# A change to a kernel

A Trainium2 kernel in raw Bass. Each change is traced through the code before it is run; then its result is given, and at the end why.

## The inputs

From the reference program:

~~~python
kernel_name = 'mk_lm_tower_d1_tok_ids256_r4_a9478b'
~~~

The reference program's inputs, by name, type and shape:

~~~text
x: int32 [128, 128]
L0_tok_emb_table: float32 [25001, 64]
L0_tok_geo_table: float32 [25001, 64]
L0_tok_visit_table: float32 [25001, 24]
L0_tok_w_item: float32 [64, 64]
L0_tok_b_item: float32 [64]
L0_tok_w_geo: float32 [64, 64]
L0_tok_b_geo: float32 [64]
L0_tok_w_visit: float32 [24, 64]
L0_tok_b_visit: float32 [64]
L0_tok_w_fuse: float32 [192, 64]
L0_tok_b_fuse: float32 [64]
L0_tok_ln_gamma: float32 [64]
L0_tok_ln_beta: float32 [64]
L0_attn_Wq: float32 [64, 64]
L0_attn_bq: float32 [64]
L0_attn_Wk: float32 [64, 64]
L0_attn_bk: float32 [64]
L0_attn_Wv: float32 [64, 64]
L0_attn_bv: float32 [64]
L0_attn_Wo: float32 [64, 64]
L0_attn_bo: float32 [64]
L0_ffn_attention_mask: float32 [8, 1, 1, 1024]
L0_ffn_wr: float32 [64, 1]
L0_ffn_br: float32 [1]
L0_ffn_w1: float32 [64, 256]
L0_ffn_b1: float32 [256]
L0_ffn_w2: float32 [256, 64]
L0_ffn_b2: float32 [64]
~~~

## The kernel

This version passes the check below. Parts that the changes do not touch are left out, as marked.

~~~python
from contextlib import ExitStack
import concourse.bass as bass
from concourse import mybir
F32 = mybir.dt.float32
F32R = mybir.dt.float32r
BF16 = mybir.dt.bfloat16
I32 = mybir.dt.int32
ALU = mybir.AluOpType
ACT = mybir.ActivationFunctionType
AX = mybir.AxisListType.X
P = 128
D = 64
VD = 24
FEAT = 2 * D + VD
HEADS = 4
HD = D // HEADS
HID = 4 * D
GB = 4
NG = P // GB
GT = GB * P
KEEP = P // 2 - 1
LN_EPS = 1e-5
SCALE = HD ** -0.5
# ... lines 24 to 26 left out
PARTS = ((0, TAIL), (TAIL, P))
DVE_SUMS = ((0, 16), (16, 8), (24, 16), (40, 8), (48, 8), (56, 8), (TAIL, 8), (P - GB, GB))
POOL_SUMS = ((64, 8), (72, 8), (80, 8), (88, 8), (96, 8), (104, 8), (TAIL + 8, 4))
ACT_SCALES = (2, 5)
# ... lines 31 to 37 stand in the diff
    ("b_ig", 1), ("b_vi", 1), ("b_fu", 1), ("b_q", 1), ("b_k", 1), ("b_1", 2), ("lo_row", 1),
]
COL, _at = {}, 0
for _n, _c in _COLS:
# ... lines 42 to 48 stand in the diff
            return ctx.enter_context(nc.sbuf_tensor(name, shape, dt))
        def sem(name):
# ... lines 51 to 61 stand in the diff
        ident_bf = sb("ident_bf", [P, P], BF16)
        ones_r = sb("ones_r", [P, P], F32R)
        g_tenth = sb("g_tenth", [P, D])
        b_tenth = sb("b_tenth", [P, D])
        bq_lo = sb("bq_lo", [P, 1])
# ... lines 67 to 70 left out
        Y = sb("Y", [P, P, D])
        W = sb("W", [P, P])
        idx = [sb(f"idx{p}", [P, GB], I32) for p in range(2)]
        G = [sb(f"G{p}", [P, GB, FEAT]) for p in range(2)]
        gv = sb("gv", [P, GB, VD])
        ig_in = sb("ig_in", [P, GT])
        vi_in = sb("vi_in", [P, P])
        cat = sb("cat", [P, GT])
# ... lines 79 to 82 left out
        rs1, rs2, rs3 = (sb(f"rs{n}", [P, GB]) for n in (1, 2, 3))
        minus_half = sb("minus_half", [P, GB])
        t1 = sb("t1", [P, GB, D])
# ... lines 86 to 93 stand in the diff
        k_pair = [sb(f"k_pair{p}", [P, 2, GT], F32R) for p in range(2)]
        k_bd = sb("k_bd", [P, GB, HEADS, P], F32R)
        k_hi = [sb(f"k_hi{p}", [P, GT], F32R) for p in range(2)]
        k_lo = [sb(f"k_lo{p}", [P, GT], F32R) for p in range(2)]
        V = [sb(f"V{p}", [P, GB, HEADS, HD + 1]) for p in range(2)]
        neg_max = sb("neg_max", [P, P])
        max_t = sb("max_t", [GB * HEADS, P], F32R)
        max_row = sb("max_row", [P, GB, HEADS * P], F32R)
        prob = sb("prob", [P, GB, HEADS, P])
        rsum = sb("rsum", [P, GB, HEADS])
# ... lines 104 to 111 stand in the diff
        left = sb("left", [P, P])
        top = sb("top", [P, 8])
        over = sb("over", [P, P])
        equal = sb("equal", [P, P])
        order = sb("order", [P, P])
# ... lines 117 to 123 stand in the diff
        zeros_ready = sem("zeros_ready")
        bd_zeros_ready = sem("bd_zeros_ready")
        ids_ready = sem("ids_ready")
# ... lines 127 to 129 left out
        S = {n: sem(n) for n in (
            "idx_ready", "gv_ready", "gt_ready", "vt_ready", "gt_out", "vt_out", "ig_ready",
            "vi_ready",
# ... lines 133 to 144 stand in the diff
            sem(n) for n in ("wT_ready", "vector_step", "coefT_ready", "cT_ready", "coef_ready"))
        scaled, summed, pool_scaled, pool_summed = (
            sem(n) for n in ("scaled", "summed", "pool_scaled", "pool_summed"))
# ... lines 148 to 150 left out
        def wait(eng, name, per, g, k=None, alone=False):
            k = per if k is None else k
            if type(g) is int:
                if g < 0:
                    return
                if g >= NG:
                    g, k = NG - 1, per
            eng.wait_ge(S[name], g * per + k)
            if alone and type(g) is not int:
                eng.sem_inc(passed, 1)
        def ends(eng, name, per, g, k=None, alone=False):
            if type(g) is int:
                wait(eng, name, per, g, k, alone)
        def on(g):
            return type(g) is not int or 0 <= g < NG
        def of(tile, g):
            return tile[:, bass.ds(g * GB, GB)]
        def pipeline(eng, step, ahead=2):
# ... lines 169 to 173 left out
                    step(t * 2 + (FIRST + odd), odd, t + FIRST // 2)
            for i in range(FIRST + 2 * turns, NG + 2):
# ... lines 176 to 183 stand in the diff
        @block.sync
        def _(sp):
            sp.dma_start(ids_sb[:, :], ids).then_inc(ids_in, 16)
            sp.dma_start(wt[:, :], packed).then_inc(consts_in, 16)
            sp.wait_ge(zeros_ready, 4)
            sp.wait_ge(bd_zeros_ready, 1)
            def step(i, odd, half):
                b, c = i + 1, i
                if on(c):
                    wait(sp, "max_t_ready", 1, c)
                    wait(sp, "st_ready", GB, c - 1)
                    sp.dma_start(max_row[0:1, :, :].rearrange("p b (h q) -> p (b h) q", h=HEADS
                                                              ).bitcast(F32),
                                 max_t[:, :].bitcast(F32)).then_inc(S["max_row_in"], 16)
                if on(b):
                    wait(sp, "kh_ready", 1, b)
                    wait(sp, "s_ready", GB, b - 1)
                    for h in range(HEADS):
                        rows = slice(32 * h, 32 * h + 32)
                        sp.dma_start(k_bd[rows, :, h, :].bitcast(F32),
                                     k_hi[1 - odd][rows, :].rearrange("p (b k) -> p b k", b=GB
                                                                      ).bitcast(F32)
                                     ).then_inc(S["k_bd_in"], 16)
                    wait(sp, "st_ready", GB, b - 2)
                    for pair in range(2):
                        rows = slice(64 * pair, 64 * pair + 64)
# ... lines 210 to 212 left out
                    wait(sp, "qs_ready", 1, b)
                    for h in range(HEADS):
                        rows = slice(32 * h, 32 * h + 32)
# ... lines 216 to 221 left out
                    wait(sp, "kl_ready", 1, b)
                    for pair in range(2):
                        rows = slice(64 * pair, 64 * pair + 64)
# ... lines 225 to 228 left out
            def store(first, count):
                sp.dma_start(out[first:first + count, :, :].rearrange("b t d -> t b d"),
                             R[:, first:first + count, :]).then_inc(stored, 16)
# ... lines 232 to 243 left out
        def _(pool):
            def fetch(g, par):
                pool.tensor_copy(idx[par][:, :], of(idx_all, g)).then_inc(S["idx_ready"], 1)
                wait(pool, "idx_ready", 1, g, alone=True)
                wait(pool, "gt_ready", 1, g - 2, alone=True)
                wait(pool, "gv_ready", 1, g - 2, alone=True)
                wait(pool, "u_ready", 1, g - 2, alone=True)
# ... lines 251 to 255 left out
            def rstd(mv, rs, src, dst, g):
                wait(pool, src, 1, g, alone=True)
                pool.tensor_scalar(rs[:, :], mv[:, :, 1], LN_EPS, None, ALU.add
                                   ).then_inc(S[dst], 1)
                wait(pool, dst, 2, g, 1, alone=True)
                pool.tensor_tensor(rs[:, :], rs[:, :], minus_half[:, :], ALU.pow
                                   ).then_inc(S[dst], 1)
            def visit(g, par, g_half):
                pool.wait_ge(gathered[par], g_half * 64 + 64)
                wait(pool, "vt_ready", 1, g - 1, alone=True)
# ... lines 266 to 273 left out
            for p in range(2):
                last = pool.memset(V[p][:, :, :, HD:HD + 1], 1.0)
            last.then_inc(zeros_ready, 1)
# ... lines 277 to 279 left out
            def add_routed(n):
                first, count = POOL_SUMS[n]
                part = slice(first, first + count)
# ... lines 283 to 288 left out
            def step(i, odd, half):
# ... lines 290 to 294 left out
                if on(d):
                    wait(pool, "x3_ready", 1, d, alone=True)
                    wait(pool, "w_ready", 1, d - 1, alone=True)
                    pool.tensor_tensor(xw[:, :, :], x3[:, :, :],
                                       w["wr"].unsqueeze(1).to_broadcast([P, GB, D]), ALU.mult
                                       ).then_inc(S["xw_ready"], 1)
                    pool.tensor_tensor(of(R, d), of(R, d), x3[:, :, :], ALU.add
                                       ).then_inc(S["r_ready"], 1)
                if on(a):
                    wait(pool, "h1_ready", 1, a - 1, alone=True)
# ... lines 305 to 308 left out
                    wait(pool, "u0_ready", 1, a, alone=True)
# ... lines 310 to 313 left out
                if on(a):
                    rstd(mv1, rs1, "mv1_ready", "rs1_ready", a)
                    wait(pool, "rs1_ready", 2, a, alone=True)
# ... lines 317 to 320 left out
                if type(i) is int and i >= NG - 1:
                    pool.wait_ge(coef_ready, 1)
                    wait(pool, "y_ready", 1, TAIL // GB - 1)
                    last = len(POOL_SUMS) - 1
# ... lines 325 to 331 left out
        def _(act):
            def scale_routed(n):
                act.wait_ge(coef_ready, 1)
                wait(act, "y_ready", 1, TAIL // GB - 1)
                first, count = DVE_SUMS[n]
                for q in range(first, first + count):
                    last = act.activation(Y[:, q, :], Y[:, q, :], ACT.Copy, scale=coef[:, q:q + 1])
                last.then_inc(act_scaled, 1)
# ... lines 340 to 346 left out
            def step(i, odd, half):
                a, b, c, e, d = i + 2, i + 1, i, i - 1, i - 2
                if on(a):
                    wait(act, "gt_ready", 1, a)
                    act.activation(ig_in[:, :], bank[4][:, :], ACT.Copy).then_inc(S["gt_out"], 1)
                    wait(act, "vt_ready", 1, a)
                    act.activation(vi_in[0:GB * VD, :], bank[5][0:GB * VD, 0:P], ACT.Copy
                                   ).then_inc(S["vt_out"], 1)
                    wait(act, "ig_ready", 1, a)
                    act.activation(cat[:, :], bank[6][:, :], ACT.Gelu, bias=w["b_ig"]
                                   ).then_inc(S["cat_ready"], 1)
                    wait(act, "vi_ready", 1, a)
                    act.activation(catv[:, :], bank[7][:, 0:2 * P], ACT.Gelu, bias=w["b_vi"]
                                   ).then_inc(S["catv_ready"], 1)
                if on(a):
                    wait(act, "fu_ready", 1, a)
                    ends(act, "ft_ready", 1, a - 1)
                    act.activation(fused[:, :], bank[6][:, 0:2 * P], ACT.Gelu, bias=w["b_fu"]
                                   ).then_inc(S["fused_ready"], 1)
# ... lines 366 to 403 stand in the diff
                        wait(act, "st_ready", GB, c, s + 1)
                        act.activation(prob[:, s, :, :].rearrange("p h q -> p (h q)"),
                                       bank[s][:, :], ACT.Exp, scale=SCALE
                                       ).then_inc(S["prob_ready"], 1)
                    if s == 0 and on(e) and not late(i):
# ... lines 409 to 411 left out
        def _(dve):
            dve.wait_ge(ids_in, 16)
            dve.tensor_scalar(idx_all[:, :], ids_sb[:, :], 0, 25000, ALU.max, ALU.min
                              ).then_inc(ids_ready, 1)
            dve.tensor_scalar(valid[:, :], ids_sb[:, :], 0, None, ALU.not_equal
# ... lines 417 to 433 stand in the diff
            dve.tensor_copy(wo_part[:, 1, :], wo_rest[:, 0, :]).then_inc(vector_step, 1)
            dve.wait_ge(vector_step, 3)
            dve.tensor_tensor(wo_rest[:, 1, :], wo_rest[:, 0, :], wo_part[:, 1, :], ALU.subtract
# ... lines 437 to 439 left out
            for tile in q_bd:
                dve.memset(tile[:, :, :, :, :].bitcast(F32), 0.0)
            dve.memset(k_bd[:, :, :, :].bitcast(F32), 0.0).then_inc(bd_zeros_ready, 1)
# ... lines 443 to 445 left out
            def stats(src, st, done, g):
                for b in range(GB):
                    last = dve.bn_stats(st[:, b, :], src(b))
                last.then_inc(S[done], 1)
            def moments(st, mv, st_done, mv_done, g):
                wait(dve, st_done, 1, g, alone=True)
                for b in range(GB):
                    last = dve.bn_aggr(mv[:, b, :], st[:, b, :])
                last.then_inc(S[mv_done], 1)
            def normalize(dst, src, mv, rs, done, g):
                for b in range(GB):
# ... lines 457 to 468 stand in the diff
            n = [setup_steps]
            def done(ins):
# ... lines 471 to 473 left out
            def take_weights(part):
                rows = slice(0, PARTS[part][1] - PARTS[part][0])
                dve.wait_ge(wT_ready, part + 1)
                done(dve.tensor_scalar(wt_rank[rows, :], bank[4 * (1 - part)][rows, 0:P],
                                       w["br"][rows, :], None, ALU.add))
            def rounds(part, r0, r1):
                rows = slice(0, PARTS[part][1] - PARTS[part][0])
                for r in range(r0, r1):
                    src = left if r else wt_rank
                    done(dve.max(top[rows, :], src[rows, :]))
                    done(dve.match_replace(left[rows, :], top[rows, :], src[rows, :], LOWEST))
            def select(part):
                rows = slice(0, PARTS[part][1] - PARTS[part][0])
# ... lines 487 to 500 left out
            def take_coef(part):
                dve.wait_ge(cT_ready, part + 1)
                first, end = PARTS[part]
                dve.tensor_copy(coef[:, first:end], bank[4][:, 0:end - first]
                                ).then_inc(coef_ready, 1)
                dve.wait_ge(coef_ready, part + 1)
            def add_routed(n):
                first, count = DVE_SUMS[n]
                part = slice(first, first + count)
                if n in ACT_SCALES:
                    dve.wait_ge(act_scaled, ACT_SCALES.index(n) + 1)
                else:
                    dve.tensor_tensor(Y[:, part, :], Y[:, part, :],
                                      coef[:, part].unsqueeze(2).to_broadcast([P, count, D]),
                                      ALU.mult).then_inc(scaled, 1)
                    dve.wait_ge(scaled, n + 1 - sum(m < n for m in ACT_SCALES))
                dve.tensor_tensor(R[:, part, :], R[:, part, :], Y[:, part, :], ALU.add
                                  ).then_inc(summed, 1)
# ... lines 519 to 525 stand in the diff
                for s in seqs:
                    wait(dve, "s_ready", GB, c, s + 1)
                    dve.tensor_reduce(neg_max[:, HEADS * s:HEADS * s + HEADS],
                                      bank[s][:, :].rearrange("p (h k) -> p h k", h=HEADS),
                                      AX, ALU.max, negate=True).then_inc(S["max_ready"], 1)
            def step(i, odd, half):
                a, b, c, e, d = i + 2, i + 1, i, i - 1, i - 2
                if on(d):
                    wait(dve, "wo_ready", 1, d)
                    dve.tensor_tensor(of(R, d), of(R, d),
                                      wo_bank(d)[:, 0:GB * D].rearrange("p (b d) -> p b d", b=GB),
                                      ALU.add).then_inc(S["h2_ready"], 1)
                if on(b):
                    moments(st2, mv2, "st2_ready", "mv2_ready", b)
                if on(d):
                    wait(dve, "h2_ready", 1, d, alone=True)
                    stats(kept(d), st3, "st3_ready", d)
                if on(c):
                    maxima(c, (0,))
                if on(d):
                    moments(st3, mv3, "st3_ready", "mv3_ready", d)
                if on(c):
                    maxima(c, (1,))
                if type(i) is int and i == NG - 2:
# ... lines 550 to 560 stand in the diff
                    add_routed(1 if i == NG else 4)
# ... lines 562 to 572 stand in the diff
                    wait(dve, "pv_ready", 1, e)
                    dve.reciprocal(rsum[:, :, :], pv[:, :, :, HD]).then_inc(S["rsum_ready"], 1)
                    wait(dve, "rsum_ready", 1, e)
                    ends(dve, "ot_ready", 1, e - 1)
                    dve.tensor_tensor(
                        o[:, :, 0:D].rearrange("p b (h d) -> p b h d", h=HEADS), pv[:, :, :, 0:HD],
                        rsum[:, :, :].unsqueeze(3).to_broadcast([P, GB, HEADS, HD]), ALU.mult
                    ).then_inc(S["o_ready"], 1)
                if on(b):
                    wait(dve, "qm_ready", 1, b)
# ... lines 583 to 590 stand in the diff
                if on(b):
# ... lines 592 to 599 stand in the diff
                    wait(dve, "mv1_ready", 1, a)
                    for s in range(GB):
                        last = dve.scalar_tensor_tensor(t1[:, s, :], ft[:, s, :], mv1[:, s, 0:1],
                                                        g_tenth[:, :], ALU.subtract, ALU.mult)
                    last.then_inc(S["t1_ready"], 1)
# ... lines 605 to 624 stand in the diff
                    wait(dve, "rm1_ready", 1, a)
                    for s in range(GB):
                        last = dve.scalar_tensor_tensor(kept(a)(s), t1[:, s, :], rs1[:, s:s + 1],
                                                        u[:, s, :], ALU.mult, ALU.add)
                    last.then_inc(S["h1_ready"], 1)
                if on(a):
                    wait(dve, "h1_ready", 1, a, alone=True)
# ... lines 632 to 637 left out
                if type(i) is int and i == NG - 1:
                    take_coef(0)
                    wait(dve, "r_ready", 1, TAIL // GB - 1)
                    add_routed(0)
                if on(d) and not late(i):
# ... lines 643 to 653 left out
            wait(dve, "r_ready", 1, NG - 1)
# ... lines 655 to 659 left out
        def _(pe):
            pe.wait_ge(consts_ready, 1)
            pe.wait_ge(zeros_ready, 3)
            mm = nc.tensor.matmul
            def attention_t(e):
                ends(pe, "o_ready", 1, e)
                wait(pe, "t1_ready", 1, e + 3)
                for s in range(GB):
                    last = mm(bank[5][:, s * P // 2:(s + 1) * P // 2].bitcast(BF16),
                              o[:, s, :], ident_bf[:, :], start=True, stop=True,
                              is_transpose=True)
                last.then_inc(S["ot_ready"], 1)
            def project(e):
                wait(pe, "o_t_ready", 1, e)
                if late(e + 1):
                    ends(pe, "prob_ready", GB, e)
                else:
                    ends(pe, "hid_ready", 2, e - 1)
                for s in range(GB):
                    for n in range(3):
                        last = mm(wo_bank(e)[:, s * D:(s + 1) * D],
                                  o_t[0:D + 1, s * P:(s + 1) * P], wo_part[0:D + 1, n, :],
                                  start=(n == 0), stop=(n == 2))
                last.then_inc(S["wo_ready"], 1)
            def ffn_second(d):
# ... lines 685 to 692 stand in the diff
                first, end = PARTS[part]
                wait(pe, "w_ready", 1, end // GB - 1)
                wait(pe, "v_out", 1, NG - 2 + part)
                mm(bank[4 * (1 - part)][0:end - first, 0:P], W[:, first:end], ident,
                   start=True, stop=True, is_transpose=True).then_inc(wT_ready, 1)
            def coefficients(part):
                rows = slice(0, PARTS[part][1] - PARTS[part][0])
                pe.wait_ge(coefT_ready, part + 1)
                mm(bank[4][:, rows], coef_t[rows, :], ident[rows, rows],
                   start=True, stop=True, is_transpose=True).then_inc(cT_ready, 1)
            def values(e, odd, seqs):
                for s in seqs:
                    for h in range(HEADS):
                        at = (s * HEADS + h) * (HD + 1)
                        last = mm(bank[5][:, at:at + HD + 1], prob[:, s, h, :],
                                  V[1 - odd][:, s, h, :], start=True, stop=True)
# ... lines 709 to 720 stand in the diff
                a, b, c, e, d = i + 2, i + 1, i, i - 1, i - 2
                if type(i) is int and i == NG - 2:
# ... lines 723 to 725 left out
                if on(a):
                    pe.wait_ge(gathered[odd], (half + 1) * 64 + 64)
                    wait(pe, "v_out", 1, a - 2)
                    for s in range(GB):
                        last = mm(bank[4][:, s * P:(s + 1) * P], G[odd][:, s, 0:2 * D], ident,
                                  start=True, stop=True, is_transpose=True)
                    last.then_inc(S["gt_ready"], 1)
                if on(a):
                    wait(pe, "gv_ready", 1, a)
                    ends(pe, "t1_ready", 1, a - 1)
                    wait(pe, "o_t_ready", 1, a - 4)
                    mm(bank[5][0:GB * VD, 0:P], gv[:, :, :].rearrange("p b d -> p (b d)"), ident,
                       start=True, stop=True, is_transpose=True).then_inc(S["vt_ready"], 1)
                if on(c):
                    wait(pe, "k_bd_in", 64, c)
# ... lines 741 to 748 stand in the diff
                    wait(pe, "h2_ready", 1, a - 4)
                    mm(bank[6][:, :], w["w_ig"], ig_in[:, :], start=True, stop=True
                       ).then_inc(S["ig_ready"], 1)
                if on(e):
                    ends(pe, "prob_ready", GB, e)
                    ends(pe, "v_out", 1, e)
                    wait(pe, "vt_out", 1, e + 3)
                    values(e, odd, (0,))
                if on(a):
                    wait(pe, "vt_out", 1, a)
                    ends(pe, "y_ready", 1, a - 5)
                    for n in range(2):
                        last = mm(bank[7][:, n * P:(n + 1) * P],
                                  w["w_vi"][0:GB * VD, n * P:(n + 1) * P], vi_in[0:GB * VD, :],
                                  start=True, stop=True)
                    last.then_inc(S["vi_ready"], 1)
                if on(e):
                    values(e, odd, (1,))
                if on(a):
                    wait(pe, "catv_ready", 1, a)
                    mm(bank[6][:, 0:2 * P], w["w_fv"], catv[:, :], start=True, stop=False)
                    for n, wf in enumerate(("w_fe", "w_fo")):
                        last = mm(bank[6][:, 0:2 * P], w[wf],
                                  cat[:, :].rearrange("p (r s q) -> p s r q", r=2, s=2)[:, n],
# ... lines 773 to 783 stand in the diff
                    values(e, odd, (2,))
                if on(c):
                    wait(pe, "max_ready", GB, c)
                    mm(bank[0][:, 0:P], neg_max[:, :], ident, start=True, stop=True,
# ... lines 788 to 811 stand in the diff
                if type(i) is int and i == NG + 1:
                    ffn_second(NG - 2)
                if on(a):
                    wait(pe, "fused_ready", 1, a)
                    wait(pe, "o_ready", 1, a - 3)
                    for n in range(2):
                        last = mm(bank[5][:, n * P:(n + 1) * P], fused[:, n * P:(n + 1) * P],
                                  ident, start=True, stop=True, is_transpose=True)
                    last.then_inc(S["ft_ready"], 1)
                if on(d):
# ... lines 822 to 839 stand in the diff
                    pe.wait_ge(q_bd_in[odd], half * 128 + 128)
                    pe.wait_ge(k_pair_in[odd], half * 64 + 64)
                    scores_t(c, odd, (0,))
                if on(c):
                    scores_t(c, odd, (1, 2))
                    if type(c) is int and c == NG - 1:
                        coefficients(0)
                    wait(pe, "kl_ready", 1, c + 1)
                    scores_t(c, odd, (3,))
                if on(e) and not late(i):
                    attention_t(e)
                if on(d) and not late(i):
                    ffn_second(d)
                if on(e) and not late(i):
# ... lines 854 to 857 left out
def kernel(x, L0_tok_emb_table, L0_tok_geo_table, L0_tok_visit_table, L0_tok_w_item,
           L0_tok_b_item, L0_tok_w_geo, L0_tok_b_geo, L0_tok_w_visit, L0_tok_b_visit,
           L0_tok_w_fuse, L0_tok_b_fuse, L0_tok_ln_gamma, L0_tok_ln_beta, L0_attn_Wq, L0_attn_bq,
           L0_attn_Wk, L0_attn_bk, L0_attn_Wv, L0_attn_bv, L0_attn_Wo, L0_attn_bo,
           L0_ffn_attention_mask, L0_ffn_wr, L0_ffn_br, L0_ffn_w1, L0_ffn_b1, L0_ffn_w2,
           L0_ffn_b2):
    import numpy as np
    import concourse.bacc as bacc
    from concourse.bass_utils import run_bass_kernel_spmd
    c = {n: np.zeros((P, b - a), np.float32) for n, (a, b) in COL.items()}
    def per_head(wt):
        wt = wt.reshape(wt.shape[0], HEADS, 1, HD)
# ... lines 870 to 876 stand in the diff
    for s in range(GB):
        at = (s // 2) * P + (s % 2) * D
        c["w_vi"][s * VD:(s + 1) * VD, at:at + D] = np.asarray(L0_tok_w_visit)
    wf = np.asarray(L0_tok_w_fuse)
    c["w_fe"][:, :D] = c["w_fo"][:, D:] = wf[:P]
    c["w_fv"][:D, :D] = c["w_fv"][D:, D:] = wf[P:]
    c["w_2"][:, :D], c["w_2"][:, D:] = np.asarray(L0_ffn_w2)[:P], np.asarray(L0_ffn_w2)[P:]
    c["w_o"][:D], c["w_o"][D] = np.asarray(L0_attn_Wo).T, np.asarray(L0_attn_bo)
    c["ident"][:] = np.eye(P, dtype=np.float32)
    for n, src in (("gamma", L0_tok_ln_gamma), ("beta", L0_tok_ln_beta), ("bv", L0_attn_bv),
                   ("b2", L0_ffn_b2), ("wr", L0_ffn_wr), ("br", L0_ffn_br)):
        c[n][:] = np.asarray(src).reshape(1, -1)
    c["b_ig"][:D, 0], c["b_ig"][D:, 0] = np.asarray(L0_tok_b_item), np.asarray(L0_tok_b_geo)
    for n, src in (("b_vi", L0_tok_b_visit), ("b_fu", L0_tok_b_fuse)):
        c[n][:D, 0] = c[n][D:, 0] = np.asarray(src)
    for n, src in (("b_q", L0_attn_bq), ("b_k", L0_attn_bk)):
# ... lines 893 to 908 left out
~~~

## The check

Each version is built for the chip and then run in the instruction-level simulator with its race detector on. The run must end, and the outputs must be finite and agree with the reference within bounds. A version can fail by a data race, a semaphore race, a deadlock, NaN or inf, wrong values, a read of memory that it has not written, or a refusal by the build. The simulator fills memory that was never written with NaN and refuses most reads of bytes that still belong to an earlier tile. The race detector takes semaphore waits and drains, with what follows from them, as order. Queue order serves between TensorE's matmuls and transposes, except in the row-tile case below; on another engine it does not order a compute instruction's write after an earlier compute instruction's read, whatever the distance. It also counts as data races, when nothing orders them, two engines on one PSUM bank and 32-partition quadrant, reads included; two matmuls from different row tiles of one tiling mode into one bank and quadrant; and two Pool instructions in which different Q7 cores both read or both write the same 16 partitions, the cores being counted from each operand's start partition. A wait on an engine's compute instruction covers its earlier compute instructions. Most reads of SBUF or PSUM bytes last written under another tensor's name are refused, padding included.

## Change 1, to the kernel above

~~~diff
--- before.py
+++ after.py
@@ -31,7 +31,7 @@
 STORES = "DPDDPDDPPPDPDPD"
 SPLIT_ROUNDS = 4
 _COLS = [
-    ("w_q", P), ("w_k", P), ("w_v", D), ("w_1", HID),
+    ("w_q", P), ("w_k", P), ("w_v", P), ("w_1", HID),
     ("w_ig", P), ("w_vi", 2 * P), ("w_fe", P), ("w_fo", P), ("w_fv", P), ("w_2", 2 * D),
     ("w_o", D), ("ident", P),
     ("gamma", D), ("beta", D), ("bv", D), ("b2", D), ("wr", D), ("br", 1),
@@ -42,7 +42,6 @@
     COL[_n] = (_at, _at + _c)
     _at += _c
 PACKED = _at
-SPLIT = COL["w_1"][1]
 def build(nc, ids, table, packed, out):
     with ExitStack() as ctx:
         def sb(name, shape, dt=F32):
@@ -51,11 +50,6 @@
             return ctx.enter_context(nc.semaphore(name))
         wt = sb("wt", [P, PACKED])
         w = {n: wt[:, a:b] for n, (a, b) in COL.items()}
-        w_hi = sb("w_hi", [P, SPLIT], F32R)
-        w_lo = sb("w_lo", [P, SPLIT], F32R)
-        hi = {n: w_hi[:, COL[n][0]:COL[n][1]] for n in ("w_q", "w_k", "w_1")}
-        lo = {n: w_lo[:, COL[n][0]:COL[n][1]] for n in ("w_q", "w_k", "w_1")}
-        v_parts = sb("v_parts", [P, 2, D], F32R)
         wo_part = sb("wo_part", [P, 3, D], BF16)
         wo_rest = sb("wo_rest", [P, 2, D])
         ident = w["ident"]
@@ -86,8 +80,7 @@
         u = sb("u", [P, GB, D])
         u0 = sb("u0", [P, GB, D])
         x2 = sb("x2", [P, GB, D])
-        x2s = sb("x2s", [P, GB, 2, D], F32R)
-        x2t = sb("x2t", [P, GT], F32R)
+        x2t = sb("x2t", [P, 2 * P])
         q_mask = sb("q_mask", [P, GT])
         q_s = sb("q_s", [P, GT], F32R)
         q_bd = [sb(f"q_bd{p}", [P, GB, 2, 2, P], F32R) for p in range(2)]
@@ -104,8 +97,7 @@
         o = sb("o", [P, GB, P], BF16)
         o_t = sb("o_t", [P, GT], BF16)
         x3 = sb("x3", [P, GB, D])
-        x3s = sb("x3s", [P, GB, 2, D], F32R)
-        x3t = sb("x3t", [P, GT], F32R)
+        x3t = sb("x3t", [P, 2 * P])
         xw = sb("xw", [P, GB, D])
         hid = sb("hid", [P, 2, GT])
         wt_rank = sb("wt_rank", [P, P])
@@ -117,7 +109,8 @@
         room = sb("room", [P, 1])
         coef_t = sb("coef_t", [P, P])
         coef = sb("coef", [P, P])
-        bank = [ctx.enter_context(nc.psum_tensor(f"bank{n}", [P, 512], F32)) for n in range(8)]
+        psum = ctx.enter_context(nc.psum_tensor("psum", [P, 8, 512], F32))
+        bank = [psum[:, n, :] for n in range(8)]
         ids_in = sem("ids_in")
         consts_in = sem("consts_in")
         consts_ready = sem("consts_ready")
@@ -133,12 +126,12 @@
             "cat_ready", "catv_ready", "fu_ready", "fused_ready", "ft_ready",
             "st1_ready", "mv1_ready", "rs1_ready", "rm1_ready", "t1_ready",
             "u0_ready", "u_ready", "h1_ready", "st2_ready", "mv2_ready", "rs2_ready", "x2_ready",
-            "x2h_ready", "x2s_ready", "xt_ready", "x2t_ready", "q_ready", "k_ready", "v_ready",
-            "qm_ready", "qs_ready", "kh_ready", "kl_ready", "v_lo_ready", "v_out", "k_bd_in",
+            "xt_ready", "x2t_ready", "q_ready", "k_ready", "v_ready",
+            "qm_ready", "qs_ready", "kh_ready", "kl_ready", "v_out", "k_bd_in",
             "s_ready", "max_ready", "mt_ready", "max_t_ready", "max_row_in", "st_ready",
             "prob_ready", "pv_ready", "rsum_ready", "o_ready", "ot_ready", "o_t_ready", "wo_ready",
-            "h2_ready", "st3_ready", "mv3_ready", "rs3_ready", "x3_ready", "x3h_ready",
-            "x3s_ready", "xw_ready", "w_ready", "r_ready", "x3t_ready", "x3t_out", "f1_ready",
+            "h2_ready", "st3_ready", "mv3_ready", "rs3_ready", "x3_ready",
+            "xw_ready", "w_ready", "r_ready", "x3t_ready", "x3t_out", "f1_ready",
             "hid_ready", "f2_ready", "y_ready",
         )}
         wT_ready, vector_step, coefT_ready, cT_ready, coef_ready = (
@@ -176,8 +169,15 @@
                 step(i, i % 2, i // 2)
         def late(i):
             return type(i) is int and i >= NG
-        def ffn_bank(d, n):
-            return bank[2 - n] if late(d + 1) else bank[7 - n]
+        def ffn_bank(d):
+            return 1 if late(d + 1) else 6
+        def two_banks(first, part):
+            return psum[:, first:first + 2, part * 2 * P:(part + 1) * 2 * P]
+        def by_row(tile):
+            return tile.rearrange("p (r n) -> p r n", r=2)
+        def slot(s):
+            at = s % 2 * 2 + s // 2
+            return slice(at * P, (at + 1) * P), at
         def wo_bank(e):
             return bank[3] if late(e + 1) else bank[6]
         block = ctx.enter_context(nc.Block())
@@ -366,38 +366,40 @@
                 if on(b):
                     wait(act, "xt_ready", 1, b)
                     ends(act, "v_ready", 1, b - 1)
-                    act.activation(x2t[:, :], bank[4][:, :], ACT.Copy).then_inc(S["x2t_ready"], 1)
+                    act.activation(x2t[:, :], bank[4][:, 0:2 * P], ACT.Copy).then_inc(S["x2t_ready"], 1)
                 if on(c):
                     wait(act, "mt_ready", 1, c)
                     ends(act, "max_row_in", 16, c - 1)
                     act.activation(max_t[:, :], bank[0][0:GB * HEADS, 0:P], ACT.Copy
                                    ).then_inc(S["max_t_ready"], 1)
                 if on(b):
-                    wait(act, "q_ready", 1, b)
+                    wait(act, "q_ready", 2, b)
                     ends(act, "qs_ready", 1, b - 1)
-                    act.activation(q_mask[:, :].bitcast(F32R), bank[4][:, :], ACT.Identity,
-                                   bias=bq_lo[:, :], scale=w["lo_row"]).then_inc(S["qm_ready"], 1)
+                    act.activation(by_row(q_mask[:, :]).bitcast(F32R), two_banks(3, 0),
+                                   ACT.Identity, bias=bq_lo[:, :], scale=w["lo_row"]
+                                   ).then_inc(S["qm_ready"], 1)
                 if late(i):
                     scale_routed(ACT_SCALES[i - NG])
                 if on(d):
                     wait(act, "x3t_ready", 1, d)
-                    act.activation(x3t[:, :], ffn_bank(d, 0)[:, :], ACT.Copy
+                    act.activation(x3t[:, :], bank[ffn_bank(d) + 1][:, 0:2 * P], ACT.Copy
                                    ).then_inc(S["x3t_out"], 1)
                 if on(e) and late(i):
                     attention_out(e)
                 if on(b):
-                    wait(act, "k_ready", 1, b)
+                    wait(act, "k_ready", 2, b)
                     if on(b - 2):
                         act.wait_ge(k_pair_in[1 - odd], (half + odd) * 64)
                     ends(act, "k_bd_in", 64, b - 2)
-                    act.activation(k_hi[1 - odd][:, :], bank[3][:, :], ACT.Identity,
+                    act.activation(by_row(k_hi[1 - odd][:, :]), two_banks(3, 1), ACT.Identity,
                                    bias=w["b_k"]).then_inc(S["kh_ready"], 1)
                 if on(d):
                     ends(act, "f2_ready", 1, d - 1)
                     for m in range(2):
-                        wait(act, "f1_ready", 2, d, m + 1)
-                        act.activation(hid[:, m, :], ffn_bank(d, m)[:, :], ACT.Gelu_apprx_tanh,
-                                       bias=w["b_1"][:, m:m + 1]).then_inc(S["hid_ready"], 1)
+                        wait(act, "f1_ready", 4, d, 2 * m + 2)
+                        act.activation(by_row(hid[:, m, :]), two_banks(ffn_bank(d), m),
+                                       ACT.Gelu_apprx_tanh, bias=w["b_1"][:, m:m + 1]
+                                       ).then_inc(S["hid_ready"], 1)
                 for s in range(GB):
                     if on(c):
                         ends(act, "pv_ready", 1, c - 1)
@@ -417,17 +419,12 @@
                               ).then_inc(ids_ready, 1)
             dve.memset(ones_r[:, :].bitcast(F32), 1.0)
             dve.wait_ge(consts_in, 16)
-            dve.tensor_copy(w_hi[:, :], wt[:, 0:SPLIT])
-            dve.tensor_copy(v_parts[:, 0, :], w["w_v"])
             dve.tensor_copy(wo_part[:, 0, :], w["w_o"])
             dve.tensor_copy(ident_bf[:, :], ident)
             dve.tensor_scalar(g_tenth[:, :], w["gamma"], 0.1, None, ALU.mult)
             dve.tensor_scalar(b_tenth[:, :], w["beta"], 0.1, None, ALU.mult)
             dve.tensor_tensor(bq_lo[:, :], w["b_q"], w["lo_row"], ALU.mult).then_inc(vector_step, 1)
             dve.wait_ge(vector_step, 1)
-            dve.tensor_tensor(w_lo[:, :], wt[:, 0:SPLIT], w_hi[:, :].bitcast(F32), ALU.subtract)
-            dve.tensor_tensor(v_parts[:, 1, :], w["w_v"], v_parts[:, 0, :].bitcast(F32),
-                              ALU.subtract)
             dve.tensor_tensor(wo_rest[:, 0, :], w["w_o"], wo_part[:, 0, :], ALU.subtract
                               ).then_inc(vector_step, 1)
             dve.wait_ge(vector_step, 2)
@@ -457,12 +454,6 @@
                     last = dve.tensor_scalar(dst[:, b, :], src(b), mv[:, b, 0:1], rs[:, b:b + 1],
                                              ALU.subtract, ALU.mult)
                 last.then_inc(S[done], 1)
-            def split_hi(dst, src, done):
-                dve.tensor_copy(dst[:, :, 0, :], src[:, :, :]).then_inc(S[done], 1)
-            def split_lo(dst, src, hi_done, done, g):
-                wait(dve, hi_done, 1, g)
-                dve.tensor_tensor(dst[:, :, 1, :], src[:, :, :], dst[:, :, 0, :].bitcast(F32),
-                                  ALU.subtract).then_inc(S[done], 1)
             def kept(g):
                 return lambda s: R[:, bass.ds(g * GB + s, 1), :].rearrange("p b d -> p (b d)")
             ft = bank[5][:, 0:GB * D].rearrange("p (b d) -> p b d", b=GB)
@@ -519,7 +510,7 @@
             def ffn_out(d):
                 wait(dve, "f2_ready", 1, d)
                 dve.tensor_tensor(
-                    of(Y, d), ffn_bank(d, 0)[:, 0:GB * D].rearrange("p (b d) -> p b d", b=GB),
+                    of(Y, d), bank[ffn_bank(d) + 1][:, 0:GB * D].rearrange("p (b d) -> p b d", b=GB),
                     w["b2"].unsqueeze(1).to_broadcast([P, GB, D]), ALU.add
                 ).then_inc(S["y_ready"], 1)
             def maxima(c, seqs):
@@ -550,11 +541,8 @@
                     take_weights(0)
                 if on(b):
                     wait(dve, "rs2_ready", 2, b)
+                    ends(dve, "xt_ready", 1, b - 1)
                     normalize(x2, kept(b), mv2, rs2, "x2_ready", b)
-                    wait(dve, "x2_ready", 1, b)
-                    ends(dve, "xt_ready", 1, b - 1)
-                    split_hi(x2s, x2, "x2h_ready")
-                    split_lo(x2s, x2, "x2h_ready", "x2s_ready", b)
                 if on(c):
                     maxima(c, (2, 3))
                 if late(i):
@@ -562,11 +550,8 @@
                 if on(d):
                     wait(dve, "rs3_ready", 2, d)
                     ends(dve, "r_ready", 1, d - 1)
+                    ends(dve, "x3t_ready", 1, d - 1)
                     normalize(x3, kept(d), mv3, rs3, "x3_ready", d)
-                    wait(dve, "x3_ready", 1, d)
-                    ends(dve, "x3t_ready", 1, d - 1)
-                    split_hi(x3s, x3, "x3h_ready")
-                    split_lo(x3s, x3, "x3h_ready", "x3s_ready", d)
                 if on(e):
                     pv = bank[5][:, 0:GB * HEADS * (HD + 1)].rearrange(
                         "p (b h d) -> p b h d", b=GB, h=HEADS)
@@ -583,8 +568,9 @@
                     if on(c):
                         dve.wait_ge(q_bd_in[odd], half * 128 + 128)
                     ends(dve, "s_ready", GB, b - 1)
-                    dve.scalar_tensor_tensor(q_s[:, :], bank[4][:, :], w["b_q"], q_mask[:, :],
-                                             ALU.add, ALU.subtract).then_inc(S["qs_ready"], 1)
+                    dve.scalar_tensor_tensor(by_row(q_s[:, :]), two_banks(3, 0), w["b_q"],
+                                             by_row(q_mask[:, :]), ALU.add, ALU.subtract
+                                             ).then_inc(S["qs_ready"], 1)
                 if on(a):
                     wait(dve, "ft_ready", 1, a, alone=True)
                     stats(lambda s: ft[:, s, :], st1, "st1_ready", a)
@@ -592,8 +578,8 @@
                     wait(dve, "kh_ready", 1, b)
                     if on(b - 2):
                         dve.wait_ge(k_pair_in[1 - odd], (half + odd) * 64)
-                    dve.scalar_tensor_tensor(k_lo[1 - odd][:, :], bank[3][:, :], w["b_k"],
-                                             k_hi[1 - odd][:, :].bitcast(F32),
+                    dve.scalar_tensor_tensor(by_row(k_lo[1 - odd][:, :]), two_banks(3, 1), w["b_k"],
+                                             by_row(k_hi[1 - odd][:, :]).bitcast(F32),
                                              ALU.add, ALU.subtract).then_inc(S["kl_ready"], 1)
                 if on(a):
                     moments(st1, mv1, "st1_ready", "mv1_ready", a)
@@ -605,20 +591,15 @@
                 if on(b):
                     wait(dve, "v_ready", 1, b)
                     ends(dve, "pv_ready", 1, b - 2)
-                    v_new = V[1 - odd][:, :, :, 0:HD]
-                    v_ps = bank[4][:, :].rearrange("p (b k h d) -> p b k h d", b=GB, k=2, h=HEADS)
                     dve.tensor_tensor(
-                        v_new, v_ps[:, :, 1],
+                        V[1 - odd][:, :, :, 0:HD],
+                        bank[4][:, 0:GB * D].rearrange("p (b h d) -> p b h d", b=GB, h=HEADS),
                         w["bv"].rearrange("p (h d) -> p h d", h=HEADS).unsqueeze(1).to_broadcast(
-                            [P, GB, HEADS, HD]), ALU.add).then_inc(S["v_lo_ready"], 1)
+                            [P, GB, HEADS, HD]), ALU.add).then_inc(S["v_out"], 1)
                 if on(d):
                     wait(dve, "xw_ready", 1, d)
                     dve.tensor_reduce(of(W, d), xw[:, :, :], AX, ALU.add
                                       ).then_inc(S["w_ready"], 1)
-                if on(b):
-                    wait(dve, "v_lo_ready", 1, b)
-                    dve.tensor_tensor(v_new, v_new, v_ps[:, :, 0], ALU.add
-                                      ).then_inc(S["v_out"], 1)
                 if on(a):
                     ends(dve, "t1_ready", 1, a)
                     ends(dve, "u_ready", 1, a)
@@ -685,8 +666,8 @@
                 wait(pe, "hid_ready", 2, d)
                 for s in range(GB):
                     for m in range(2):
-                        last = mm(ffn_bank(d, 0)[:, s * D:(s + 1) * D],
-                                  hid[:, m, s * P:(s + 1) * P], w["w_2"][:, m * D:(m + 1) * D],
+                        last = mm(bank[ffn_bank(d) + 1][:, s * D:(s + 1) * D],
+                                  hid[:, m, slot(s)[0]], w["w_2"][:, m * D:(m + 1) * D],
                                   start=(m == 0), stop=(m == 1))
                 last.then_inc(S["f2_ready"], 1)
             def weights_t(part):
@@ -709,12 +690,12 @@
                 return last
             def scores_t(c, odd, seqs):
                 for s in seqs:
-                    tok = slice(s * P, (s + 1) * P)
+                    tok, at = slot(s)
                     mm(bank[s][:, :], ones_r[:, :], max_row[:, s, :], start=True, stop=False)
                     for pair in range(2):
                         last = mm(bank[s][:, pair * 2 * P:(pair + 1) * 2 * P],
                                   k_pair[odd][:, pair, tok],
-                                  q_bd[odd][:, s, pair, :, :].rearrange("p h q -> p (h q)"),
+                                  q_bd[odd][:, at, pair, :, :].rearrange("p h q -> p (h q)"),
                                   start=False, stop=(pair == 1))
                     last.then_inc(S["st_ready"], 1)
             def step(i, odd, half):
@@ -741,8 +722,9 @@
                     ends(pe, "qs_ready", 1, c)
                     for s in range(GB):
                         wait(pe, "prob_ready", GB, c - 1, s + 1)
-                        mm(bank[s][:, :], q_s[:, s * P:(s + 1) * P],
-                           k_bd[:, s, :, :].rearrange("p h k -> p (h k)"), start=True, stop=True
+                        tok, at = slot(s)
+                        mm(bank[s][:, :], q_s[:, tok],
+                           k_bd[:, at, :, :].rearrange("p h k -> p (h k)"), start=True, stop=True
                            ).then_inc(S["s_ready"], 1)
                 if on(a):
                     wait(pe, "gt_out", 1, a)
@@ -773,11 +755,11 @@
                                   start=False, stop=(n == 1))
                     last.then_inc(S["fu_ready"], 1)
                 if on(b):
-                    wait(pe, "x2s_ready", 1, b)
+                    wait(pe, "x2_ready", 1, b)
                     ends(pe, "gt_out", 1, b + 1)
-                    for s in range(GB):
-                        last = mm(bank[4][:, s * P:(s + 1) * P],
-                                  x2s[:, s, :, :].rearrange("p k d -> p (k d)").bitcast(F32),
+                    for j in range(2):
+                        last = mm(bank[4][:, j * P:(j + 1) * P],
+                                  x2[:, 2 * j:2 * j + 2, :].rearrange("p r d -> p (r d)"),
                                   ident, start=True, stop=True, is_transpose=True)
                     last.then_inc(S["xt_ready"], 1)
                 if on(e):
@@ -788,24 +770,23 @@
                        is_transpose=True).then_inc(S["mt_ready"], 1)
                 if on(b):
                     wait(pe, "x2t_ready", 1, b)
-                    mm(bank[4][:, :], hi["w_q"], x2t[:, :], start=True, stop=False)
-                    mm(bank[4][:, :], lo["w_q"], x2t[:, :], start=False, stop=True
-                       ).then_inc(S["q_ready"], 1)
+                    ends(pe, "max_ready", GB, b - 1)
+                    for part, (name, done) in enumerate((("w_q", "q_ready"), ("w_k", "k_ready"))):
+                        for r in range(2):
+                            rows = slice(r * D, r * D + D)
+                            mm(bank[3 + r][:, part * 2 * P:(part + 1) * 2 * P], w[name][rows, :],
+                               x2t[rows, :], start=True, stop=True, tile_position=(r * D, 0)
+                               ).then_inc(S[done], 1)
                 if on(e):
                     values(e, odd, (3,)).then_inc(S["pv_ready"], 1)
                 if on(d):
-                    wait(pe, "x3s_ready", 1, d)
+                    wait(pe, "x3_ready", 1, d)
                     ends(pe, "catv_ready", 1, d + 4)
-                    for s in range(GB):
-                        last = mm(ffn_bank(d, 0)[:, s * P:(s + 1) * P],
-                                  x3s[:, s, :, :].rearrange("p k d -> p (k d)").bitcast(F32),
+                    for j in range(2):
+                        last = mm(bank[ffn_bank(d) + 1][:, j * P:(j + 1) * P],
+                                  x3[:, 2 * j:2 * j + 2, :].rearrange("p r d -> p (r d)"),
                                   ident, start=True, stop=True, is_transpose=True)
                     last.then_inc(S["x3t_ready"], 1)
-                if on(b):
-                    ends(pe, "max_ready", GB, b - 1)
-                    mm(bank[3][:, :], hi["w_k"], x2t[:, :], start=True, stop=False)
-                    mm(bank[3][:, :], lo["w_k"], x2t[:, :], start=False, stop=True
-                       ).then_inc(S["k_ready"], 1)
                 if on(e) and late(i):
                     attention_t(e)
                     project(e)
@@ -822,18 +803,18 @@
                     wait(pe, "x3t_out", 1, d)
                     ends(pe, "fused_ready", 1, d + 4)
                     for m in range(2):
-                        cols = slice(m * P, (m + 1) * P)
-                        mm(ffn_bank(d, m)[:, :], hi["w_1"][:, cols], x3t[:, :],
-                           start=True, stop=False)
-                        mm(ffn_bank(d, m)[:, :], lo["w_1"][:, cols], x3t[:, :],
-                           start=False, stop=True
-                           ).then_inc(S["f1_ready"], 1)
+                        for r in range(2):
+                            rows = slice(r * D, r * D + D)
+                            mm(bank[ffn_bank(d) + r][:, m * 2 * P:(m + 1) * 2 * P],
+                               w["w_1"][rows, m * P:(m + 1) * P], x3t[rows, :],
+                               start=True, stop=True, tile_position=(r * D, 0)
+                               ).then_inc(S["f1_ready"], 1)
                 if on(b):
                     wait(pe, "qs_ready", 1, b)
-                    for s in range(GB):
-                        last = mm(bank[4][:, s * P:(s + 1) * P], x2t[:, s * P:(s + 1) * P],
-                                  v_parts[:, :, :].rearrange("p k d -> p (k d)"),
-                                  start=True, stop=True)
+                    wait(pe, "kl_ready", 1, b)
+                    for j in range(2):
+                        last = mm(bank[4][:, j * P:(j + 1) * P], x2t[:, j * P:(j + 1) * P],
+                                  w["w_v"], start=True, stop=True)
                     last.then_inc(S["v_ready"], 1)
                 if on(c):
                     wait(pe, "max_row_in", 16, c)
@@ -870,7 +851,7 @@
         return np.broadcast_to(wt, (wt.shape[0], HEADS, 2, HD)).reshape(wt.shape[0], P)
     for n, src in (("w_q", L0_attn_Wq), ("w_k", L0_attn_Wk)):
         c[n][:D] = c[n][D:] = per_head(np.asarray(src).T)
-    c["w_v"][:D] = c["w_v"][D:] = np.asarray(L0_attn_Wv).T
+    c["w_v"][:D, :D] = c["w_v"][D:, D:] = np.asarray(L0_attn_Wv).T
     c["w_1"][:D] = c["w_1"][D:] = np.asarray(L0_ffn_w1)
     c["w_ig"][:D, :D] = np.asarray(L0_tok_w_item)
     c["w_ig"][D:, D:] = np.asarray(L0_tok_w_geo)
~~~

### Trace

1. The diff, in its order.
 - `w_v` widens to `P`. `SPLIT`, `w_hi`, `w_lo` and `v_parts` go.
 - `x2s` and `x3s` go. `x2t` and `x3t` become F32 `[P, 2 * P]`.
 - PSUM becomes one tensor `psum [P, 8, 512]`, with `bank[n]` as views of it.
 - Semaphores `x2h/x2s/v_lo/x3h/x3s` go.
 - `ffn_bank` returns 6, or 1 when late. `two_banks`, `by_row` and `slot` are new.
 - ACT reads q, k and hid through `two_banks`, with counts 2, 2 and 4.
 - DVE drops the splits, reads q and k through `two_banks`, and adds V once.
 - PE transposes two sequences at a time. q, k and f1 run as 64-row tiles. v becomes two matmuls and gains a `kl_ready` wait.
 - The host packs `w_v` block-diagonally.

2. Layout of q and k. The transpose of `x2[:, 2 * j:2 * j + 2, :]` gives `x2t[r*64+d, j*128+t]` = sequence 2j+r. Row tile r writes `bank[3 + r][:, part * 2 * P:...]`, so sequence 2j+r sits in bank 3+r at column part*256 + j*128. `by_row` puts it at column r*256 + j*128 of `q_s`. For s=1 `slot` gives at=2, column 256, r=1, j=0. For s=2 it gives at=1, column 128. Both agree. `k_bd[:, at]`, `q_bd[odd][:, at]`, `k_pair[..., tok]` and `hid[:, m, slot(s)[0]]` use the same order. `w_q`, `w_k` and `w_1` are filled in both halves, so each row tile finds its weights.

3. Layout of v. `x2t[:, j*P:(j+1)*P]` against a block-diagonal `w_v` gives columns j*128 + r*64, which is s*64. That is what `bank[4][:, 0:GB * D]` as `(b h d)` expects. The off-diagonal blocks are zero from `np.zeros`. The layout is right.

4. Are the new operands legal? Row tiles r=0 and r=1 start at partitions 0 and 64, matching `tile_position=(r * D, 0)`. Each output has 256 fp32 columns inside one bank, and the two row tiles go to different banks (3 and 4, or 6 and 7, or 1 and 2 when late), so no pair of row tiles shares a bank. A read of `two_banks` has dims [128, 2, 256] with a step of 512 elements between banks. The Trainium skill's advanced engine details say that one instruction may read several PSUM banks. Each `scalar_tensor_tensor` takes only one PSUM tensor. Nothing here looks refusable.

5. Waits lost with the removed splits. x2 is rewritten by `normalize` for b after `ends(dve, "xt_ready", 1, b - 1)`, which acts only on integer trips. In the loop DVE has already run `maxima(c, (0,))`, whose `s_ready` comes from a matmul issued after the previous trip's x2 transpose, so that read is covered. For x3, `wo_ready` of d was waited first, and `project` was issued after the previous x3 transpose. PE now waits `x2_ready` and `x3_ready` directly. These orders hold.

6. The v matmul. It overwrites bank 4 columns 0:256 after `qs_ready` and `kl_ready` of b. `kl` follows `kh_ready`, so both readers of both halves of bank 4 are done. Could the added wait close a cycle? `kl` on DVE needs `kh_ready` (ACT, after `k_ready`), an earlier `stats` on `ft_ready`, and `k_pair_in` of an older group. PE issues k and ft before v. No cycle appears.

7. The q and k matmuls, first trip with b=0 (i=-1). PE runs q r=0 into bank 3 columns 0:256, then q r=1 into bank 4 columns 0:256, each with `.then_inc(S[done], 1)`, so `q_ready` is 2. It goes on at once to k r=0 into bank 3 columns 256:512 and k r=1 into bank 4 columns 256:512. No wait stands between the two passes of `for part`. ACT runs `wait(act, "q_ready", 2, b)`, that is ≥ 0*2+2 = 2, then reads `two_banks(3, 0)`, which is banks 3 and 4 on all 128 partitions.
 Does anything order that ACT read against the k matmuls? `q_ready` covers the q matmuls and earlier ones only. `k_ready` is waited by ACT only later, before `k_hi`. PE does not wait for `qm_ready` before k. Nothing orders them.
 The columns are disjoint, but the Trainium skill's PSUM page says that collisions go by bank × 32-partition quadrant, also for disjoint columns, and that guarding must be by bank. In the previous code q was in bank 4 and k in bank 3, so this overlap did not exist.

8. The same places between ACT and DVE. After `qm_ready`, DVE reads `two_banks(3, 0)` for `q_s`. ACT goes on to `k_hi`, which reads `two_banks(3, 1)` after `k_ready` = 2, again in banks 3 and 4. ACT's waits before `k_hi` for b=0 are `k_ready` alone, since the others concern older groups. DVE's `q_s` waits on `qm_ready`, not on `kh_ready`. So two engines read the same banks without order, and the check counts reads too. A middle trip, b=5, has `q_ready` ≥ 12 and `k_ready` ≥ 12, with the same gap.

9. The f1 matmuls. For m=0 PE writes bank 6 and bank 7 columns 0:256, with `f1_ready` at 4d+2. It then writes m=1 to columns 256:512 of the same banks with no wait. ACT runs `wait(act, "f1_ready", 4, d, 2 * m + 2)`; for m=0, d=0 that is 2, and it reads `two_banks(6, 0)` while m=1 may be writing banks 6 and 7. In the last trip (d = NG-1) the banks are 1 and 2 with the same gap. Formerly m=0 and m=1 had separate banks.

10. Weighing. The layout, weights and lost waits hold up, and no cycle was found. The first fault met should be at b=0: ACT's `q_mask` read of banks 3 and 4 is unordered with PE's k writes to those banks. The `k_hi` against `q_s` reads and the f1 halves repeat it. It stems from missing semaphore order, so it should show on any schedule that the race detector judges by waits. The forecast is a data race through a PSUM bank conflict.

Verdict before the run: it fails with a data race (chance of passing: 4 in 100).

### Result

The version failed with a data race.

~~~text
PsumBankConflict: PSUM bank conflict (core 0): Activation READ(psum) and the earlier PE WRITE(psum) both use PSUM bank 3, partitions 0-31, and nothing orders them: the earlier instruction is PE instruction #29 and engine Activation is only synchronized with PE instructions through #28.
Prior Instruction I-2404 :  PE Matmult out=[dt.float32@psum_set+1792:[[4096, 128], [1, 256]]] in=[dt.float32@x2t_set:[[256, 64], [1, 256]], dt.float32@wt_set+128:[[2057, 64], [1, 128]]] start_tensor_calc=True stop_tensor_calc=True tile_size=(64, 128) tile_position=(0, 0)  update:S[k_ready]++1
Current Instruction I-909 : ACT Activation wait:S[q_ready]>=2 out=[dt.float32r@q_mask_set:[[512, 128], [1, 512]]] in=[dt.float32@psum_set+1536:[[4096, 128], [512, 2], [1, 256]], dt.float32@bq_lo_set:[[1, 128], [1, 1]], dt.float32@wt_set+2056:[[2057, 128], [1, 1]], 0] func=ActivationFunctionType.Identity  update:S[qm_ready]++1
~~~

## Trying a fix

Step 7 found it. `psum_set+1792` is column 256 of bank 3, where `k_ready` row tile 0 writes; I-909 reads `two_banks(3, 0)` from 1536 after `q_ready>=2`, which covers PE only through #28. The repair must also order the reads of step 8 and the f1 halves of step 9.

~~~diff
--- before.py
+++ after.py
@@ -772,10 +772,9 @@
                     wait(pe, "x2t_ready", 1, b)
                     ends(pe, "max_ready", GB, b - 1)
-                    for part, (name, done) in enumerate((("w_q", "q_ready"), ("w_k", "k_ready"))):
-                        for r in range(2):
-                            rows = slice(r * D, r * D + D)
-                            mm(bank[3 + r][:, part * 2 * P:(part + 1) * 2 * P], w[name][rows, :],
-                               x2t[rows, :], start=True, stop=True, tile_position=(r * D, 0)
-                               ).then_inc(S[done], 1)
+                    for r in range(2):
+                        rows = slice(r * D, r * D + D)
+                        mm(bank[3 + r][:, 0:2 * P], w["w_q"][rows, :],
+                           x2t[rows, :], start=True, stop=True, tile_position=(r * D, 0)
+                           ).then_inc(S["q_ready"], 1)
                 if on(e):
                     values(e, odd, (3,)).then_inc(S["pv_ready"], 1)
@@ -788,4 +787,11 @@
                                   ident, start=True, stop=True, is_transpose=True)
                     last.then_inc(S["x3t_ready"], 1)
+                if on(b):
+                    wait(pe, "qs_ready", 1, b)
+                    for r in range(2):
+                        rows = slice(r * D, r * D + D)
+                        mm(bank[3 + r][:, 2 * P:4 * P], w["w_k"][rows, :],
+                           x2t[rows, :], start=True, stop=True, tile_position=(r * D, 0)
+                           ).then_inc(S["k_ready"], 1)
                 if on(e) and late(i):
                     attention_t(e)
@@ -804,4 +810,6 @@
                     ends(pe, "fused_ready", 1, d + 4)
                     for m in range(2):
+                        if m:
+                            wait(pe, "hid_ready", 2, d, 1)
                         for r in range(2):
                             rows = slice(r * D, r * D + D)
~~~

`qs_ready` follows `qm_ready`, so both q reads precede the k writes and `k_hi`. The f1 wait for 2d+1 puts ACT's first read before the second half. A deadlock is the new risk: DVE needs `pv_ready` before `q_s`, hence k now stands after `values(e, odd, (3,))` and the x3 transposes. ACT reaches `hid` with only earlier PE work needed. Left-out waits and a hidden bank conflict remain possible. Chance of passing: 80 in 100.

The patched version failed with a data race.

~~~text
RaceCondition: Single-core race (core 0)
READ(t1) without proper synchronization with prior op WRITE(t1) which is DVE instruction #280, but this READ is only synchronized with DVE instructions through #279.
Prior Instruction I-1861 : DVE TensorScalarPtr wait:S[mv1_ready]>=R[DVE_tmp_1841] out=[dt.float32@t1_set:[[256, 128], [1, 64]]] in=[dt.float32@psum_set+2560:[[4096, 128], [1, 64]], dt.float32@mv1_set:[[8, 128], [1, 1]], dt.float32@g_tenth_set:[[64, 128], [1, 64]]] op0=AluOpType.subtract reverse0=False op1=AluOpType.mult reverse1=False apply_transpose=False is_tensor_scalar_addr=False is_scalar_tensor_tensor=True is_tensor_tensor_scan=False negate_second_output=False 
[cut]
~~~

### A second try, on top of the first

The first fault is gone; one that it hid shows. DVE instruction #280, I-1861, writes `t1` from `ft` in the register-counted loop, and a later read knows DVE only through #279, likely the last `bn_aggr` behind `mv1_ready`. The message is cut before the reader; by the code it is DVE's `h1` pass, `kept(a)(s), t1[:, s, :]`. Its guard `ends(dve, "t1_ready", 1, a)` acts only where `type(g) is int`. In the loop the change's removed line `wait(dve, "v_lo_ready", 1, b)` covered `t1`, because a wait on DVE's V instruction covers DVE's earlier ones. The remaining `rm1_ready` wait does not follow `t1`. The repair must wait `t1_ready` in every trip. The removed `x2` and `x3` waits leave no such gap: `mv2`, `mv3`, `rsum` and `st1` keep waits of their own.

~~~diff
--- before.py
+++ after.py
@@ -602,5 +602,5 @@
                                       ).then_inc(S["w_ready"], 1)
                 if on(a):
-                    ends(dve, "t1_ready", 1, a)
+                    wait(dve, "t1_ready", 1, a)
                     ends(dve, "u_ready", 1, a)
                     wait(dve, "rm1_ready", 1, a)
~~~

`t1_ready` is raised by the last of DVE's four `t1` writes, so waiting for a+1 orders all four before the `h1` reads in loop trips too. The wait names an earlier instruction of the same queue and cannot deadlock. Tracing the other same-engine reuses on DVE through a trip found each covered. What remains is left-out code and a further race behind this one. Chance of passing: 83 in 100.

The patched version passed the check.

The bank conflict is no longer reported, and ordering `t1` clears the race that stood behind it. This cures by order, not by quieting; the patched version was not run on a chip. It gives up overlapping q reads with k writes, and the first `hid` read with the second f1 half. No run tested the f1 hunk alone. What raises `rm1_ready` is left out and the second message is cut before the reader, so the second try inferred both. The pass after that one added wait on DVE bears them out.

## Why change 1 failed

The deciding rule is the check's: two engines on one PSUM bank and quadrant need order, reads included. The Trainium skill's PSUM page supports it, since different columns of one bank still collide. Whole banks per result were the earlier protection.

The second fault follows another rule: the check takes semaphore waits and drains, with what follows from them, as order, and on DVE a read of what an earlier DVE instruction wrote needs such order too. A wait that looks local can carry order for neighbours. `v_lo_ready` was meant for V, yet it was the wait in the loop that ordered `t1` before `h1`, where `ends` does nothing.

A chip can fail on the first fault too, where the two accesses overlap in time: the PSUM page measured a TensorE write against a ScalarE read at disjoint columns raising `PSUM_COLLISION`, and colliding readers mostly get wrong data. Whether a chip would read `t1` stale was not tried: DVE's V add and its `W` reduction stand between the `t1` writes and the read.

The trace in hindsight. Step 7 decided it, with the right threshold of 2 for group 0. Its first trip, i=-1, rests on left-out loop bounds, but the message's count confirms group 0. Both messages come from the run after the build, and the first prints the 64-row tile and the two-bank read, so the build accepted both, as step 4 expected. Steps 8 and 9 hold by the code but were not run to a message. Step 5 fell short: it weighed `x2` and `x3` but not the removed `v_lo_ready` wait, so step 10's claim that the lost waits hold up was false. The patched version supplies order at all these places.

To carry over. When a change packs two results into column halves of the same PSUM banks, check that every two accesses by different engines to one bank and quadrant are ordered, reads against reads included, because order is needed per bank and quadrant and not per column. When it removes a wait, check also which earlier instructions of the engine that raised the semaphore the wait had covered.
